# A change to a kernel

A Trainium2 kernel in Tile for eight cores. Each change is traced through the code before it is run; then its result is given, and at the end why.

## The inputs

From the reference program:

~~~python
kernel_name = 'mk_adj_resnorm_d4_adj_r2_09accc'
~~~

The reference program's inputs, by name, type and shape, before any split over the cores:

~~~text
x: bfloat16 [16, 512, 128]
adj: bfloat16 [512, 512]
L0_gnn_node_vec1: bfloat16 [512, 10]
L0_gnn_node_vec2: bfloat16 [10, 512]
L0_gnn_W: bfloat16 [896, 128]
L0_gnn_b: bfloat16 [128]
L1_gnn_W1: bfloat16 [256, 128]
L1_gnn_b1: bfloat16 [256]
L1_gnn_g1: bfloat16 [256]
L1_gnn_be1: bfloat16 [256]
L1_gnn_W2: bfloat16 [128, 256]
L1_gnn_b2: bfloat16 [128]
L1_gnn_g2: bfloat16 [128]
L1_gnn_be2: bfloat16 [128]
L2_gnn_Wg0: bfloat16 [128, 128]
L2_gnn_bg0: bfloat16 [128]
L2_gnn_Wg1: bfloat16 [128, 128]
L2_gnn_bg1: bfloat16 [128]
L2_gnn_Wih: bfloat16 [4, 512, 128]
L2_gnn_Whh: bfloat16 [4, 512, 128]
L2_gnn_bih: bfloat16 [4, 512]
L2_gnn_bhh: bfloat16 [4, 512]
L3_gnn_alpha_train: bfloat16 [512]
L3_gnn_w: bfloat16 [128, 128]
L3_gnn_d: bfloat16 [128]
L3_gnn_fc_in_w: bfloat16 [128, 128]
L3_gnn_fc_in_b: bfloat16 [128]
~~~

## The kernel

This version passes the check below. Parts that the changes do not touch are left out, as marked.

~~~python
import math
from contextlib import ExitStack
from concourse import mybir
BF = mybir.dt.bfloat16
F32 = mybir.dt.float32
I32 = mybir.dt.int32
ALU = mybir.AluOpType
ACTF = mybir.ActivationFunctionType
AX = mybir.AxisListType
def input_shard_spec():
    return {"x": (("core_a", "core_b", "hbm"), None, None)}
def kernel(tc, ins, outs):
    nc = tc.nc
    out = outs[0]
    GROUPS = [list(range(8))]
    DT = 1.0 / 8.0
    EPS = 1e-5
    S128 = math.sqrt(128.0)
    V, A, P, TE = nc.vector, nc.scalar, nc.gpsimd, nc.tensor
    mm = nc.tensor.matmul
    GATE = [2, 0, 1, 3]
    with ExitStack() as es:
        sb = es.enter_context(tc.sbuf_pool(name="sb", bufs=1))
        wk = es.enter_context(tc.sbuf_pool(name="wk", bufs=2))
        pp = es.enter_context(tc.psum_pool(name="pp", bufs=1))
        es.enter_context(tc.manual_schedule())
        cnt = [0]
        def T(shape, dt, name):
            return sb.tile(shape, dt, name=name)
        def PS(bank, shape=(128, 512), dt=F32):
            cnt[0] += 1
            return pp.tile(list(shape), dt, name="ps%d" % cnt[0], offset=2048 * bank)
# ... lines 33 to 38 left out
        W2n = T([128, 256], BF, "W2n")
        Wg0 = T([128, 128], BF, "Wg0")
        Wg1 = T([128, 128], BF, "Wg1")
        Wihn = T([128, 4, 4, 128], BF, "Wihn")
        Whhn = T([128, 3, 4, 128], BF, "Whhn")
        w3 = T([128, 128], BF, "w3")
        fc = T([128, 128], BF, "fc")
        alp = T([128, 4], BF, "alp")
        b8 = T([128, 4, 128], BF, "b8")
        cols = T([128, 12], BF, "cols")
        adjv = ins["adj"].rearrange("(p t) m -> p t m", t=4)
# ... lines 50 to 54 left out
        nc.scalar.dma_start(out=W0[:], in_=ins["L0_gnn_W"].rearrange("(k d) o -> d k o", d=128))
        A.preload_act_table_set("natural_log_exp_and_others")
        idn = T([128, 128], BF, "idn")
        ones = T([128, 128], BF, "ones")
        nones = T([128, 1], BF, "nones")
        E4 = T([128, 4, 512], BF, "E4")
        onesw = T([128, 512], BF, "onesw")
        V.memset(idn[:], 0.0)
        V.memset(onesw[:], 1.0)
        V.memset(ones[:], 1.0)
        V.memset(E4[:], 0.0)
        V.memset(nones[:], -1.0)
        V.memset(b8[:], 0.0)
        P.affine_select(out=idn[:], in_=idn[:], compare_op=ALU.not_equal, fill=1.0, base=0,
                        pattern=[[-1, 128]], channel_multiplier=1)
        Cm = T([128, 128], BF, "Cm")
        P.tensor_scalar(Cm[:], idn[:], -1.0 / 128.0, None, ALU.add)
        P.affine_select(out=E4[:], in_=E4[:], compare_op=ALU.not_equal, fill=1.0, base=0,
                        pattern=[[1, 4], [-1, 512]], channel_multiplier=4)
        def col(name, j, n=1):
            nc.sync.dma_start(out=cols[:, j:j + n], in_=ins[name][:].rearrange("(c p) -> p c", p=128))
# ... lines 76 to 95 left out
        b0c, g1c, be1c, g2c, be2c = cols[:, 0:1], cols[:, 1:3], cols[:, 3:5], cols[:, 5:6], cols[:, 6:7]
        bg0c, bg1c, d3c, fcbc = cols[:, 7:8], cols[:, 8:9], cols[:, 9:10], cols[:, 10:11]
        def bc(ap, n=128):
            return ap.to_broadcast([128, n])
        def rep4(ap, k=4):
            return ap.unsqueeze(1).to_broadcast([ap.shape[0], k, 128])
        def rb(ap):
            return ap.unsqueeze(2).to_broadcast([128, ap.shape[1], 128])
        WihT = T([128, 4, 4, 128], BF, "WihT")
        WhhT = T([128, 3, 4, 128], BF, "WhhT")
# ... lines 106 to 112 left out
        Q = T([128, 9, 128], F32, "Q")
# ... lines 114 to 116 left out
        S = T([128, 8, 128], F32, "S")
        Fb = T([128, 9, 128], F32, "Fb")
        G = T([128, 9, 128], BF, "G")
        bin9 = T([128, 9], F32, "bin9")
        bef = T([128, 9, 128], F32, "bef")
        bet = T([128, 9, 128], BF, "bet")
        ind = T([128, 4, 256], BF, "ind")
        icol = T([128, 4], BF, "icol")
        Dg0 = T([128, 128], BF, "Dg0")
        ale = T([128, 4], F32, "ale")
        alcb = T([128, 4], BF, "alcb")
        PT = T([128, 4, 512], BF, "PT")
        tmpP = T([128, 4, 512], BF, "tmpP")
        CB = [float(math.comb(8, a)) for a in range(9)]
        def f_tr(W, D, q, bank, eng):
            p = PS(bank, (128, 4, 128), BF)
            for s in range(4):
                TE.transpose(p[:, s, :], W[:, q, GATE[s], :], idn[:])
            return lambda e=eng: e(out=D[:, q], in_=p[:])
        def f_c0():
            P.tensor_copy(out=idf[:], in_=idn[:])
            P.tensor_scalar(idc[:], idf[:], 1.0 - DT, None, ALU.mult)
            P.tensor_scalar(Q[:, 0, :], idf[:], -1.0 / 128.0, None, ALU.add)
            P.tensor_scalar(S[:, 7, :], Q[:, 0, :], DT, None, ALU.mult)
            for a in range(9):
                P.memset(bin9[:, a:a + 1], CB[a])
        def f_m2():
            p = PS(2, (128, 128))
            mm(p[:], lhsT=wTf[:, 1, :], rhs=wTf[:, 0, :], start=True, stop=True)
            V.scalar_tensor_tensor(out=M1[:], in0=p[:], scalar=DT, in1=idc[:], op0=ALU.mult, op1=ALU.add)
        def f_a():
            p = PS(3, (128, 2, 128))
            mm(p[:, 0, :], lhsT=M1[:], rhs=Q[:, 0, :], start=True, stop=True, skip_group_check=True)
            mm(p[:, 1, :], lhsT=M1[:], rhs=M1[:], start=True, stop=True, skip_group_check=True)
            A.copy(out=Q[:, 1, :], in_=p[:, 0, :])
            A.copy(out=M2[:], in_=p[:, 1, :])
        def f_b():
            p = PS(0, (128, 3, 128))
            mm(p[:, 0:2, :], lhsT=M2[:], rhs=Q[:, 0:2, :], start=True, stop=True, skip_group_check=True)
            mm(p[:, 2, :], lhsT=M2[:], rhs=M2[:], start=True, stop=True, skip_group_check=True)
            A.copy(out=Q[:, 2:4, :], in_=p[:, 0:2, :])
            A.copy(out=M4[:], in_=p[:, 2, :])
        def f_c():
            p = PS(0, (128, 4, 128))
            mm(p[:], lhsT=M4[:], rhs=Q[:, 0:4, :], start=True, stop=True)
            return lambda: A.copy(out=Q[:, 4:8, :], in_=p[:])
        def f_d():
            p = PS(6, (128, 128))
            mm(p[:], lhsT=M4[:], rhs=Q[:, 4, :], start=True, stop=True)
            return lambda: V.tensor_copy(out=Q[:, 8, :], in_=p[:])
        def f_S(a, bank):
            p = PS(bank, (128, 128))
            mm(p[:], lhsT=ImM[:], rhs=S[:, a, :], start=True, stop=True)
            def ev():
                V.scalar_tensor_tensor(out=S[:, a - 1, :], in0=Q[:, 8 - a, :], scalar=DT * CB[a], in1=p[:],
                                       op0=ALU.mult, op1=ALU.add)
                if a == 1:
                    P.tensor_add(out=S[:, 0, :], in0=S[:, 0, :], in1=Q[:, 0, :])
            return ev
        def f_F(i, bank):
            p = PS(bank, (128, 3, 128))
            mm(p[:], lhsT=fcf[:], rhs=Q[:, 3 * i:3 * i + 3, :], start=True, stop=True)
            return lambda eng: eng(out=Fb[:, 3 * i:3 * i + 3, :], in_=p[:])
        def f_G(a):
            if a == 8:
                P.tensor_copy(out=G[:, 8, :], in_=Fb[:, 0, :])
            else:
                P.tensor_scalar(Fb[:, 8 - a, :], Fb[:, 8 - a, :], CB[a], None, ALU.mult)
                P.tensor_add(out=G[:, a, :], in0=Fb[:, 8 - a, :], in1=S[:, a, :])
        betc = T([128, 9], BF, "betc")
        Qb = T([128, 9, 128], BF, "Qb")
        def f_B0(bank):
            p = PS(bank, (128, 9))
            for k in range(9):
                mm(p[:, k:k + 1], lhsT=Qb[:, k, :], rhs=fcbc, start=True, stop=True, skip_group_check=True)
            return lambda: V.tensor_mul(out=betc[:], in0=p[:], in1=bin9[:])
        def f_B(i, bank, eng):
            p = PS(bank, (128, 3, 128))
            for j in range(3):
                mm(p[:, j, :], lhsT=bc(betc[:, 3 * i + j:3 * i + j + 1]), rhs=idn[:], start=True, stop=True,
                   skip_group_check=True)
            eng(out=bet[:, 3 * i:3 * i + 3, :], in_=p[:])
        def f_al():
            V.tensor_scalar(ale[:], ale[:], 1.0, None, ALU.add)
            V.reciprocal(ale[:], ale[:])
            V.tensor_scalar(alcb[:], ale[:], 0.5 * DT, None, ALU.mult)
        def f_ind():
            P.tensor_add(out=icol[:], in0=idn[:, 0:4], in1=idn[:, 4:8])
            for s in range(4):
                P.tensor_copy(out=ind[:, s, :], in_=bc(icol[:, GATE[s]:GATE[s] + 1], 256))
            P.tensor_mul(out=Dg0[:], in0=idn[:], in1=bc(bg0c))
        def f_PT(u):
            P.tensor_sub(out=tmpP[:, u, :], in0=AT[:, u, :], in1=E4[:, u, :])
            P.tensor_mul(out=PT[:, u, :], in0=tmpP[:, u, :], in1=al_bc[:])
        def warm(bank, n, w=512):
            p = PS(bank)
            for _ in range(n):
                mm(p[:, 0:w], lhsT=onesw[:, 0:128], rhs=onesw[:, 0:w], start=True, stop=True)
# ... lines 215 to 220 left out
        V.tensor_copy(out=nv1T[:], in_=p[0:10])
# ... lines 222 to 233 left out
        def expo(t):
            e = wk.tile([128, 512], BF, name="e")
            A.activation(e[:], zs[t][:], ACTF.Exp, bias=nmx[:, t:t + 1], accum_out=ssum[:, t:t + 1])
        AT = T([128, 4, 512], BF, "AT")
        pA = [PS(b, (128, 4, 128), BF) for b in (5, 6, 7, 0)]
        for t in range(4):
            for u in range(4):
                TE.transpose(pA[u][:, t, :], A_sb[:, t, u::4], idn[:])
        def evA(eng, u):
            eng(out=AT[:, u, :].rearrange("q (p t) -> q t p", t=4), in_=pA[u][:])
        expo(0)
# ... lines 245 to 256 left out
        A.copy(out=xT[:, 0, :].rearrange("q (p t) -> q t p", t=4), in_=p[:, 0])
        pxT = p
        def bcast(cl, name, bank, eng):
            p = PS(bank)
            for t in range(4):
# ... lines 262 to 268 left out
        P.tensor_add(out=wt[:, 0, :], in0=W0[:, 0, :], in1=idn[:])
        P.tensor_add(out=wt[:, 1:3, :], in0=W0[:, 1:3, :], in1=W0[:, 3:5, :])
        P.tensor_copy(out=wt[:, 3:5, :], in_=W0[:, 5:7, :])
# ... lines 272 to 276 left out
        V.tensor_reduce(out=wm[:], in_=wt[:], op=ALU.add, axis=AX.X)
        V.tensor_scalar(wm[:], wm[:], -1.0 / 128.0, None, ALU.mult)
        Wc = T([128, 5, 128], BF, "Wc")
        P.tensor_tensor(out=Wc[:], in0=wt[:], in1=rb(wm[:]), op=ALU.add)
        AE = T([128, 4, 512], BF, "AE")
# ... lines 282 to 286 left out
        V.tensor_mul(out=a4[:], in0=ssum[:], in1=rs[:])
        V.tensor_copy(out=xT[:, 1, :].rearrange("q (p t) -> q t p", t=4), in_=pxT[:, 1])
        s_bc = T([128, 512], BF, "s_bc")
# ... lines 290 to 292 left out
        A.copy(out=s_bc[:], in_=p[:])
# ... lines 294 to 309 left out
        A.copy(out=wTf[:, 0, :], in_=p_m1[:])
# ... lines 311 to 325 left out
        def l0mm(b, ks):
            for k in ks:
                for t in range(4):
                    src = xT[:, b, t::4] if k == 0 else scl[:, k - 1, b, t::4]
                    mm(pl0[b][:, t, :], lhsT=src, rhs=Wc[:, k, :], start=False, stop=(t == 3 and k == 4),
                       skip_group_check=True)
# ... lines 332 to 336 left out
        AH = T([128, 4, 512], BF, "AH")
        for u in (2, 3):
            P.tensor_mul(out=AH[:, u, :], in0=AE[:, u, :], in1=di_bc[:])
        V.tensor_mul(out=AH[:, 0:2, :], in0=AE[:, 0:2, :], in1=di_bc[:].unsqueeze(1).to_broadcast([128, 2, 512]))
        f_m2()
        P.tensor_sub(out=ImM[:], in0=idf[:], in1=M1[:])
        P.tensor_copy(out=fcf[:], in_=fc[:])
        P.tensor_copy(out=fcbf[:], in_=fcbc)
# ... lines 345 to 350 left out
        def sumsq(p, n, eng, name):
            if eng is A:
                ss = T([128, n], F32, "ss" + name)
                for t in range(n):
                    j2 = wk.tile([128, 128], BF, name="j2a")
                    A.activation(j2[:], p[:, t, :], ACTF.Square, accum_out=ss[:, t:t + 1])
                return ss[:], 1.0 / 128.0
            st = T([128, n, 6], F32, "st" + name)
            mv = T([128, n, 2], F32, "mv" + name)
            for t in range(n):
                V.bn_stats(out=st[:, t, :], in_=p[:, t, :])
            for t in range(n):
                V.bn_aggr(out=mv[:, t, :], in_=st[:, t, :])
            return mv[:, :, 1], 1.0
        def rstd_act(r, ss, scale, n, name):
            l = wk.tile([128, n], F32, name="ln" + name)
            A.activation(l[:], ss, ACTF.Ln, scale=scale, bias=EPS)
            A.activation(r, l[:], ACTF.Exp, scale=-0.5)
        r0 = [T([128, 4], F32, "rl0_%d" % b) for b in range(2)]
        rd0 = [T([128, 4], F32, "rdl0_%d" % b) for b in range(2)]
        ss = [sumsq(pl0[0], 4, A, "l0"), sumsq(pl0[1], 4, V, "l0")]
# ... lines 372 to 375 left out
        A.copy(out=W12T[:], in_=pW12[:])
# ... lines 377 to 385 left out
        st1 = T([128, 2, 2, 6], F32, "st1")
        def agg1(b, us):
            for u in us:
                mm(pag[b][:], lhsT=x1d[:, b, u, :], rhs=AH[:, u, :], start=(u == 0), stop=(u == 3))
        def w1mm(b):
            for c in range(2):
                p = PS(3 + 2 * b + c)
                mm(p[:], lhsT=W12T[:, c, :], rhs=agT[:, b, :], start=True, stop=True)
                V.bn_stats(out=st1[:, c, b, :], in_=p[:])
                h1p[b, c] = p
# ... lines 396 to 398 left out
        A.copy(out=agT[:, 0, :], in_=pag[0][:])
# ... lines 400 to 402 left out
        A.copy(out=agT[:, 1, :], in_=pag[1][:])
        evS = f_S(7, 1)
# ... lines 405 to 408 left out
        def send(snd, n, name):
            rcv = T([128, 8, n, 3], F32, name)
            with tc.collective(replica_groups=GROUPS, shared_outs=[rcv[:]], sems=1) as cc:
                inc = cc.remote_dma_broadcast_einops(rcv[:].rearrange("p r c k -> p r (c k)"),
                                                     snd[:].rearrange("p c k -> p (c k)"),
                                                     remote_sem=cc.sems[0], repeat="R p f -> S p R f")
                cc.wait_inc(cc.sems[0], inc, acquire=[rcv[:]])
            return rcv
        def bn_scale(rcv, n, gam, bet, name, mid):
            mv = T([128, n, 2], F32, name + "mv")
            for c in range(n):
                V.bn_aggr(out=mv[:, c, :], in_=rcv[:, :, c, :])
            mid()
            rstd = T([128, n], F32, name + "r")
            l = T([128, n], F32, name + "l")
            A.activation(l[:], mv[:, :, 1], ACTF.Ln, bias=EPS)
            A.activation(rstd[:], l[:], ACTF.Exp, scale=-0.5)
            sc = T([128, n], F32, name + "sc")
            nsc = T([128, n], F32, name + "nsc")
            sh = T([128, n], F32, name + "sh")
            V.scalar_tensor_tensor(out=nsc[:], in0=rstd[:], scalar=-1.0, in1=gam, op0=ALU.mult, op1=ALU.mult)
            V.tensor_mul(out=sc[:], in0=rstd[:], in1=gam)
            for c in range(n):
                V.scalar_tensor_tensor(out=sh[:, c:c + 1], in0=mv[:, c, 0:1], scalar=nsc[:, c:c + 1],
                                       in1=bet[:, c:c + 1], op0=ALU.mult, op1=ALU.add)
            return sc, sh
        rcv1 = send(snd1, 2, "rcv1")
        evS()
        f_al()
        evt0 = f_tr(Wihn, WihT, 0, 2, A.copy)
        evt1 = f_tr(Wihn, WihT, 1, 7, A.copy)
        evt0()
        f_b()
        evt1()
        evt = f_tr(Wihn, WihT, 2, 0, V.tensor_copy)
        evS = f_S(6, 7)
        al_bc, al_ev = bcast(alcb, "al_bc", 2, None)
        def mid1():
            evt()
            evS()
        sc1, sh1 = bn_scale(rcv1, 2, g1c, be1c, "e1", mid1)
        fc_ev = f_c()
        oT = T([128, 2, 512], BF, "oT")
# ... lines 452 to 455 left out
        for b in range(2):
            A.activation(hh[:, b, 0, :], h1p[b, 0][:], ACTF.Relu, bias=sh1[:, 0:1], scale=sc1[:, 0:1])
            V.tensor_scalar(hl[:, b, :], h1p[b, 1][:], sc1[:, 1:2], sh1[:, 1:2], ALU.mult, ALU.add)
            V.tensor_scalar(hh[:, b, 1, :], hl[:, b, :], 0.0, None, ALU.max)
            for c in range(2):
                mm(po[b][:], lhsT=W12T[:, 2 + c, :], rhs=hh[:, b, c, :], start=(c == 0), stop=(c == 1))
        al_ev(A.copy)
        fc_ev()
        evS = f_S(5, 0)
        for b in range(2):
            V.bn_stats(out=st2[:, b, :], in_=po[b][:])
            A.copy(out=oT[:, b, :], in_=po[b][:])
        V.bn_aggr(out=snd2[:, 0, 1:3], in_=st2[:])
        rcv2 = send(snd2, 1, "rcv2")
        evS()
        px2 = [PS(3, (128, 4, 128)), PS(4, (128, 4, 128))]
        for b in range(2):
            mm(px2[b][:], lhsT=idn[:], rhs=x1[:, b], start=True, stop=False, skip_group_check=True)
        f_tr(Whhn, WhhT, 0, 5, V.tensor_copy)()
        evS = f_S(4, 0)
        evd = f_d()
        ev0 = f_F(0, 1)
        ev1 = f_F(1, 7)
        warm(6, 2)
        sc2, sh2 = bn_scale(rcv2, 1, g2c, be2c, "e2", evS)
        ev0(A.copy)
        ev1(A.copy)
        SC = T([128, 128], BF, "SC")
        DC = T([128, 128], BF, "DC")
        V.tensor_scalar(SC[:], Cm[:], sc2[:, 0:1], None, ALU.mult)
        V.tensor_scalar(DC[:], Cm[:], sh2[:, 0:1], None, ALU.mult)
        evd()
        evS = f_S(3, 5)
        evS()
        P.tensor_copy(out=Qb[:], in_=Q[:])
        x2 = T([128, 2, 4, 128], BF, "x2")
        for b in range(2):
            for t in range(4):
                mm(px2[b][:, t, :], lhsT=oT[:, b, t::4], rhs=SC[:], start=False, stop=False, skip_group_check=True)
            mm(px2[b][:], lhsT=ones[:], rhs=rep4(DC[:]), start=False, stop=True, skip_group_check=True)
        rx = [T([128, 4], F32, "rx2_%d" % b) for b in range(2)]
        warm(0, 2)
        evS = f_S(2, 5)
        ev2 = f_F(2, 1)
        evB0 = f_B0(2)
        ssx = [sumsq(px2[0], 4, A, "x2"), sumsq(px2[1], 4, V, "x2")]
        for b in range(2):
            rstd_act(rx[b][:], *ssx[b], 4, "x2%d" % b)
            V.tensor_tensor(out=x2[:, b], in0=px2[b][:], in1=rb(rx[b][:]), op=ALU.mult)
        ev2(A.copy)
        evS()
        evB0()
        hT = T([128, 2, 512], BF, "hT")
        ag = T([128, 2, 512], BF, "ag")
        h1 = T([128, 2, 512], BF, "h1")
        gr = T([128, 2, 4, 128], BF, "gr")
        pa = [PS(7), PS(1)]
        for b in range(2):
            for u in range(4):
                mm(pa[b][:], lhsT=x2[:, b, u, :], rhs=AT[:, u, :], start=(u == 0), stop=(u == 3))
            (A.copy if b == 0 else V.tensor_copy)(out=ag[:, b, :], in_=pa[b][:])
        pb = [PS(5), PS(6)]
        for b in range(2):
            mm(pb[b][:], lhsT=Dg0[:], rhs=s_bc[:], start=True, stop=False)
            mm(pb[b][:], lhsT=Wg0[:], rhs=ag[:, b, :], start=False, stop=True)
            A.activation(h1[:, b, :], pb[b][:], ACTF.Relu)
        f_S(1, 0)()
        pc = [PS(3, (128, 4, 128)), PS(4, (128, 4, 128))]
        for b in range(2):
            mm(pc[b][:], lhsT=bc(bg1c), rhs=rep4(idn[:]), start=True, stop=False, skip_group_check=True)
            for t in range(4):
                mm(pc[b][:, t, :], lhsT=h1[:, b, t::4], rhs=Wg1[:], start=False, stop=(t == 3), skip_group_check=True)
            (A.copy if b == 0 else V.tensor_copy)(out=gr[:, b], in_=pc[b][:])
        A.preload_act_table_set("sigmoid_and_others")
        HB = T([128, 2, 512], BF, "HB")
        units = []
        for b in range(2):
            us = []
            for half in range(2):
                sl = slice(256 * half, 256 * half + 256)
                us.append(dict(q=0, k=0, n=256, x=hT[:, b, sl], dst=HB[:, b, sl], last=True))
            for q, n, e in ((1, 256, 512), (2, 170, 510), (3, 128, 512)):
                for k in range(q + 1):
                    us.append(dict(q=q, k=k, n=n, x=HB[:, b, k:e:q + 1], dst=HB[:, b, q:e:q + 1], last=(k == q)))
            units.append(us)
        NU = len(units[0])
        def pre(b, i):
            if i >= NU:
                return
            u = units[b][i]
            n, q, k = u["n"], u["q"], u["k"]
            if q == 0:
                g = PS(2 * ((2 * i + b) % 3), (128, 4, 256))
            elif q < 3:
                g = PS(2 * (2 * b + i % 2), (128, 4, 256))
            else:
                g = PS(2 * b + i % 2, (128, 4, 128))
            u["g"] = g
            s = 3 if k == 0 else 2
            for lo, hi in ((0, 4),) if q == 3 else ((0, 2), (s, 4)):
                mm(g[:, lo:hi, 0:n], lhsT=b8[:, q, :], rhs=ind[:, lo:hi, 0:n], start=True, stop=False,
                   skip_group_check=True)
            if k > 0:
                for j in range(4):
                    mm(g[:, j, 0:n], lhsT=WihT[:, q, j, :], rhs=u["x"], start=False, stop=False, skip_group_check=True)
        def rec(b, i):
            u = units[b][i]
            g, n, q, k = u["g"], u["n"], u["q"], u["k"]
            for j in ((0, 1, 2, 3) if k else (0, 1, 3)):
                if k:
                    mm(g[:, j, 0:n], lhsT=WhhT[:, q - 1, j, :], rhs=units[b][i - 1]["h"], start=False,
                       stop=True, skip_group_check=True)
                else:
                    mm(g[:, j, 0:n], lhsT=WihT[:, q, j, :], rhs=u["x"], start=False, stop=True, skip_group_check=True)
        def gates(b, i):
            u = units[b][i]
            g, n, k = u["g"], u["n"], u["k"]
            gt = wk.tile([128, 256], BF, name="gt%d" % b)
            sg = wk.tile([128, 3, 256], BF, name="sg%d" % b)
            u["sg"] = sg
            A.activation(gt[:, 0:n], g[:, 0, 0:n], ACTF.Tanh)
            e = 3 if k else 2
            A.activation(sg[:, 0:e - 1, 0:n], g[:, 1:e, 0:n], ACTF.Sigmoid)
            c = wk.tile([128, 256], BF, name="c%d" % b)
            u["c"] = c
            if k:
                fcv = wk.tile([128, 256], BF, name="fc%d" % b)
                V.tensor_mul(out=c[:, 0:n], in0=sg[:, 0, 0:n], in1=gt[:, 0:n])
                V.tensor_mul(out=fcv[:, 0:n], in0=sg[:, 1, 0:n], in1=units[b][i - 1]["c"][:, 0:n])
                V.tensor_add(out=c[:, 0:n], in0=c[:, 0:n], in1=fcv[:, 0:n])
            else:
                V.tensor_mul(out=c[:, 0:n], in0=sg[:, 0, 0:n], in1=gt[:, 0:n])
        def outp(b, i, part=None):
            u = units[b][i]
            g, n = u["g"], u["n"]
            sg = u["sg"]
            if part != 1:
                A.activation(sg[:, 2, 0:n], g[:, 3, 0:n], ACTF.Sigmoid)
            if part == 0:
                return
            tcn = wk.tile([128, 256], BF, name="tc%d" % b)
            A.activation(tcn[:, 0:n], u["c"][:, 0:n], ACTF.Tanh)
            if u["last"]:
                V.tensor_mul(out=u["dst"], in0=sg[:, 2, 0:n], in1=tcn[:, 0:n])
            else:
                h = wk.tile([128, 256], BF, name="h%d" % b)
                V.tensor_mul(out=h[:, 0:n], in0=sg[:, 2, 0:n], in1=tcn[:, 0:n])
                u["h"] = h[:, 0:n]
        x3 = T([128, 2, 4, 128], BF, "x3")
        x3T = T([128, 2, 4, 128], BF, "x3T")
        mh = T([128, 8], F32, "mh")
        P.memset(mh[:], -0.5)
        st3 = T([128, 2, 4, 6], F32, "st3")
        mv3 = T([128, 2, 4, 2], F32, "mv3")
        ve3 = T([128, 2, 4], F32, "ve3")
        r3 = T([128, 2, 4], F32, "r3")
        p3 = {}
        def l_mm(b, ts, bank):
            p3[b, ts] = PS(bank, (128, len(ts), 128))
            for i, t in enumerate(ts):
                p = p3[b, ts][:, i, :]
                mm(p, lhsT=idn[:], rhs=x2[:, b, t, :], start=(i == 0), stop=False, skip_group_check=True)
                mm(p, lhsT=HB[:, b, t::4], rhs=Cm[:], start=False, stop=(i == len(ts) - 1), skip_group_check=True)
        def l_st(b, ts, t):
            V.bn_stats(out=st3[:, b, t, :], in_=p3[b, ts][:, t - ts[0], :])
        def l_ag(b, t):
            V.bn_aggr(out=mv3[:, b, t, :], in_=st3[:, b, t, :])
        def l_no(b, ts, t):
            V.tensor_scalar(x3[:, b, t, :], p3[b, ts][:, t - ts[0], :], r3[:, b, t:t + 1], None, ALU.mult)
        def l_tr(b, ts, bank, eng):
            p = PS(bank, (128, len(ts), 128), BF)
            for i, t in enumerate(ts):
                TE.transpose(p[:, i, :], x3[:, b, t, :], idn[:])
            eng(out=x3T[:, b, ts[0]:ts[-1] + 1, :], in_=p[:])
        T012, T3 = (0, 1, 2), (3,)
        VC = V.tensor_copy
        def fl(i, pos):
            if pos == 0:
                if i == 7:
                    l_mm(0, T012, 6)
                    l_mm(1, T012, 7)
                elif i == 8:
                    l_st(1, T012, 0)
                elif i == 10:
                    l_no(0, T012, 2)
                    l_no(1, T012, 0)
            else:
                if i == 7:
                    for t in T012:
                        l_st(0, T012, t)
                    f_B(0, 5, VC)
                elif i == 8:
                    l_st(1, T012, 1)
                    l_st(1, T012, 2)
                    for b in range(2):
                        for t in T012:
                            l_ag(b, t)
                    P.tensor_scalar(ve3[:, :, 0:3], mv3[:, :, 0:3, 1], EPS, None, ALU.add)
                    P.tensor_tensor(out=r3[:, :, 0:3], in0=ve3[:, :, 0:3],
                                    in1=mh[:, 0:6].rearrange("p (b t) -> p b t", b=2), op=ALU.pow)
                    f_B(1, 5, VC)
                elif i == 9:
                    l_no(0, T012, 0)
                    l_no(0, T012, 1)
                    f_B(2, 5, VC)
        for u in range(4):
            f_PT(u)
        for a in range(8, -1, -1):
            f_G(a)
        pre(0, 0)
        pre(0, 1)
        pre(1, 0)
        pe = [PS(6), PS(7)]
        for b in range(2):
            for u in range(4):
                mm(pe[b][:], lhsT=gr[:, b, u, :], rhs=AT[:, u, :], start=(u == 0), stop=(u == 3))
            if b == 0:
                A.activation(hT[:, b, :], pe[b][:], ACTF.Relu)
            else:
                V.tensor_scalar(hT[:, b, :], pe[b][:], 0.0, None, ALU.max)
        order = [(0, 0), (0, 1), (1, 0), (1, 1)]
        for b, i in order[:3]:
            rec(b, i)
        e1 = f_tr(Wihn, WihT, 3, 6, VC)
        e2 = f_tr(Whhn, WhhT, 1, 7, VC)
        for j, (b, i) in enumerate(order):
            gates(b, i)
            outp(b, i, part=0)
            if j == 0:
                e1()
                pre(1, 1)
                rec(1, 1)
                e3 = f_tr(Whhn, WhhT, 2, 6, VC)
                warm(7, 5)
            if j == 1:
                e2()
            if j > 0:
                outp(*order[j - 1], part=1)
            if j == 2:
                e3()
                pre(0, 2)
            if j == 3:
                rec(0, 2)
        outp(1, 1, part=1)
        pre(1, 2)
        for i in range(2, NU):
            if i > 2:
                rec(0, i)
            gates(0, i)
            rec(1, i)
            gates(1, i)
            pre(0, i + 1)
            pre(1, i + 1)
            fl(i, 0)
            outp(0, i)
            outp(1, i)
            fl(i, 1)
        A.preload_act_table_set("natural_log_exp_and_others")
        l_tr(0, T012, 6, VC)
        l_mm(0, T3, 4)
        l_mm(1, T3, 5)
        warm(3, 3)
        l_st(0, T3, 3)
        l_st(1, T3, 3)
        l_ag(0, 3)
        l_ag(1, 3)
        l_no(1, T012, 1)
        l_no(1, T012, 2)
        A.activation(ve3[:, :, 3], mv3[:, :, 3, 1], ACTF.Ln, bias=EPS)
        A.activation(r3[:, :, 3], ve3[:, :, 3], ACTF.Exp, scale=-0.5)
        l_no(0, T3, 3)
        l_no(1, T3, 3)
        l_tr(1, T012, 7, A.copy)
        l_tr(0, T3, 6, A.copy)
        l_tr(1, T3, 7, A.copy)
        fin = T([128, 2, 4, 128], BF, "fin")
        every = T([128, 8, 2, 4, 128], BF, "every")
        outv = out.rearrange("(r b) (p t) d -> b p r t d", b=2, t=4)
        for b in range(2):
            Zp = None
            for a in range(8, -1, -1):
                base = 4 * b + 2 * (a % 2)
                ps = [PS(base + h, (128, 2, 128)) for h in range(2)]
                def tl(t):
                    return ps[t // 2][:, t % 2, :]
                for t in range(4):
                    mm(tl(t), lhsT=x3T[:, b, t, :], rhs=G[:, a, :], start=(t % 2 == 0), stop=(a == 8),
                       skip_group_check=True)
                if a < 8:
                    order = [(u, t) for u in (0, 1) for t in range(3)]
                    order += [(u, t) for u in (2, 3) for t in range(2)]
                    order += [(u, 2) for u in (2, 3)] + [(u, 3) for u in range(4)]
                    for u, t in order:
                        mm(tl(t), lhsT=PT[:, u, t::4], rhs=Zp[:, u, :], start=False, stop=(u == 3),
                           skip_group_check=True)
                Z = wk.tile([128, 4, 128], BF if a > 0 else F32, name="Z%d" % (a > 0))
                for h in range(2):
                    V.tensor_tensor(out=Z[:, 2 * h:2 * h + 2, :], in0=ps[h][:], in1=rep4(bet[:, 8 - a, :], 2), op=ALU.add)
                Zp = Z
            sf = T([128, 4], F32, "sf%d" % b)
            rf = T([128, 4], F32, "rf%d" % b)
            for t in range(4):
                j2 = wk.tile([128, 128], BF, name="j3%d" % (t % 2))
                if t < 2:
                    A.activation(j2[:], Zp[:, t, :], ACTF.Square, accum_out=sf[:, t:t + 1])
                else:
                    V.scalar_tensor_tensor(out=j2[:], in0=Zp[:, t, :], scalar=1.0, in1=Zp[:, t, :], op0=ALU.mult,
                                           op1=ALU.mult, accum_out=sf[:, t:t + 1])
            rstd_act(rf[:], sf[:], 1.0 / 128.0, 4, "f")
            for t in range(4):
                if t < 2:
                    V.tensor_scalar(fin[:, b, t, :], Zp[:, t, :], rf[:, t:t + 1], None, ALU.mult)
                else:
                    A.mul(fin[:, b, t, :], Zp[:, t, :], rf[:, t:t + 1])
            with tc.collective(replica_groups=GROUPS, shared_outs=[every[:, :, b]], sems=1) as cc:
                inc = cc.remote_dma_broadcast_einops(every[:, :, b].rearrange("p r t d -> p r (t d)"),
                                                     fin[:, b].rearrange("p t d -> p (t d)"),
                                                     remote_sem=cc.sems[0], repeat="R p f -> S p R f")
                cc.wait_inc(cc.sems[0], inc, acquire=[every[:, :, b]])
            for hf in range(2):
                rr = slice(4 * hf, 4 * hf + 4)
                (nc.sync if hf == 0 or b == 0 else nc.scalar).dma_start(out=outv[b][:, rr], in_=every[:, rr, b])
~~~

## The check

Each version is built for the chip and then run in the instruction-level simulator with its race detector on. The run must end, and the outputs must be finite and agree with the reference within bounds. A version can fail by a data race, a semaphore race, a deadlock, NaN or inf, wrong values, a read of memory that it has not written, or a refusal by the build. The simulator fills memory that was never written with NaN and refuses most reads of bytes that still belong to an earlier tile. Tile gives a tile its slot at its first write; tiles of one tag take their slots in the order in which the code first writes them, while other ready work may be reordered; a deadlock over slots is found when the kernel is built.

## Change 1, to the kernel above

~~~diff
--- before.py
+++ after.py
@@ -18,7 +18,7 @@
     S128 = math.sqrt(128.0)
     V, A, P, TE = nc.vector, nc.scalar, nc.gpsimd, nc.tensor
     mm = nc.tensor.matmul
-    GATE = [2, 0, 1, 3]
+    GATE = [0, 1, 2, 3]
     with ExitStack() as es:
         sb = es.enter_context(tc.sbuf_pool(name="sb", bufs=1))
         wk = es.enter_context(tc.sbuf_pool(name="wk", bufs=2))
@@ -476,8 +476,11 @@
         evd = f_d()
         ev0 = f_F(0, 1)
         ev1 = f_F(1, 7)
-        warm(6, 2)
-        sc2, sh2 = bn_scale(rcv2, 1, g2c, be2c, "e2", evS)
+        evt = f_tr(Wihn, WihT, 3, 2, V.tensor_copy)
+        def mid2():
+            evS()
+            evt()
+        sc2, sh2 = bn_scale(rcv2, 1, g2c, be2c, "e2", mid2)
         ev0(A.copy)
         ev1(A.copy)
         SC = T([128, 128], BF, "SC")
@@ -494,8 +497,9 @@
                 mm(px2[b][:, t, :], lhsT=oT[:, b, t::4], rhs=SC[:], start=False, stop=False, skip_group_check=True)
             mm(px2[b][:], lhsT=ones[:], rhs=rep4(DC[:]), start=False, stop=True, skip_group_check=True)
         rx = [T([128, 4], F32, "rx2_%d" % b) for b in range(2)]
-        warm(0, 2)
         evS = f_S(2, 5)
+        evt1 = f_tr(Whhn, WhhT, 1, 0, V.tensor_copy)
+        evt2 = f_tr(Whhn, WhhT, 2, 7, V.tensor_copy)
         ev2 = f_F(2, 1)
         evB0 = f_B0(2)
         ssx = [sumsq(px2[0], 4, A, "x2"), sumsq(px2[1], 4, V, "x2")]
@@ -503,31 +507,46 @@
             rstd_act(rx[b][:], *ssx[b], 4, "x2%d" % b)
             V.tensor_tensor(out=x2[:, b], in0=px2[b][:], in1=rb(rx[b][:]), op=ALU.mult)
         ev2(A.copy)
+        A.preload_act_table_set("sigmoid_and_others")
         evS()
         evB0()
+        evt1()
+        evt2()
+        VC = V.tensor_copy
         hT = T([128, 2, 512], BF, "hT")
+        HB = T([128, 2, 512], BF, "HB")
         ag = T([128, 2, 512], BF, "ag")
         h1 = T([128, 2, 512], BF, "h1")
         gr = T([128, 2, 4, 128], BF, "gr")
-        pa = [PS(7), PS(1)]
-        for b in range(2):
+        gp = {}
+        def evac(b, dst, src, relu):
+            if b == 0:
+                A.activation(dst, src, ACTF.Relu) if relu else A.copy(out=dst, in_=src)
+            else:
+                V.tensor_scalar(dst, src, 0.0, None, ALU.max) if relu else VC(out=dst, in_=src)
+        def g1(b, us, bank):
+            if us[0] == 0:
+                gp[b] = PS(bank)
+            for u in us:
+                mm(gp[b][:], lhsT=x2[:, b, u, :], rhs=AT[:, u, :], start=(u == 0), stop=(u == 3))
+            if us[-1] == 3:
+                evac(b, ag[:, b, :], gp[b][:], False)
+        def g2(b, bank):
+            p = PS(bank)
+            mm(p[:], lhsT=Dg0[:], rhs=s_bc[:], start=True, stop=False)
+            mm(p[:], lhsT=Wg0[:], rhs=ag[:, b, :], start=False, stop=True)
+            evac(b, h1[:, b, :], p[:], True)
+        def g3(b, bank):
+            p = PS(bank, (128, 4, 128))
+            mm(p[:], lhsT=bc(bg1c), rhs=rep4(idn[:]), start=True, stop=False, skip_group_check=True)
+            for t in range(4):
+                mm(p[:, t, :], lhsT=h1[:, b, t::4], rhs=Wg1[:], start=False, stop=(t == 3), skip_group_check=True)
+            evac(b, gr[:, b], p[:], False)
+        def g4(b, bank):
+            p = PS(bank)
             for u in range(4):
-                mm(pa[b][:], lhsT=x2[:, b, u, :], rhs=AT[:, u, :], start=(u == 0), stop=(u == 3))
-            (A.copy if b == 0 else V.tensor_copy)(out=ag[:, b, :], in_=pa[b][:])
-        pb = [PS(5), PS(6)]
-        for b in range(2):
-            mm(pb[b][:], lhsT=Dg0[:], rhs=s_bc[:], start=True, stop=False)
-            mm(pb[b][:], lhsT=Wg0[:], rhs=ag[:, b, :], start=False, stop=True)
-            A.activation(h1[:, b, :], pb[b][:], ACTF.Relu)
-        f_S(1, 0)()
-        pc = [PS(3, (128, 4, 128)), PS(4, (128, 4, 128))]
-        for b in range(2):
-            mm(pc[b][:], lhsT=bc(bg1c), rhs=rep4(idn[:]), start=True, stop=False, skip_group_check=True)
-            for t in range(4):
-                mm(pc[b][:, t, :], lhsT=h1[:, b, t::4], rhs=Wg1[:], start=False, stop=(t == 3), skip_group_check=True)
-            (A.copy if b == 0 else V.tensor_copy)(out=gr[:, b], in_=pc[b][:])
-        A.preload_act_table_set("sigmoid_and_others")
-        HB = T([128, 2, 512], BF, "HB")
+                mm(p[:], lhsT=gr[:, b, u, :], rhs=AT[:, u, :], start=(u == 0), stop=(u == 3))
+            evac(b, hT[:, b, :], p[:], True)
         units = []
         for b in range(2):
             us = []
@@ -539,71 +558,72 @@
                     us.append(dict(q=q, k=k, n=n, x=HB[:, b, k:e:q + 1], dst=HB[:, b, q:e:q + 1], last=(k == q)))
             units.append(us)
         NU = len(units[0])
+        def slots(k):
+            return ((0, 0), (1, 1), (2, 2), (3, 3)) if k else ((0, 0), (1, 3), (2, 2))
         def pre(b, i):
             if i >= NU:
                 return
             u = units[b][i]
             n, q, k = u["n"], u["q"], u["k"]
-            if q == 0:
-                g = PS(2 * ((2 * i + b) % 3), (128, 4, 256))
-            elif q < 3:
-                g = PS(2 * (2 * b + i % 2), (128, 4, 256))
+            if q < 3:
+                g = PS(4 * b + 2 * (i % 2), (128, 4, 256))
             else:
-                g = PS(2 * b + i % 2, (128, 4, 128))
+                g = PS(4 * b + i % 2, (128, 4, 128))
             u["g"] = g
-            s = 3 if k == 0 else 2
-            for lo, hi in ((0, 4),) if q == 3 else ((0, 2), (s, 4)):
-                mm(g[:, lo:hi, 0:n], lhsT=b8[:, q, :], rhs=ind[:, lo:hi, 0:n], start=True, stop=False,
+            if k:
+                parts = ((slice(0, 4), slice(0, 4)),) if q == 3 else ((slice(0, 2), slice(0, 2)), (slice(2, 4), slice(2, 4)))
+            elif q == 3:
+                parts = ((slice(0, 2), slice(0, 4, 3)), (slice(2, 3), slice(2, 3)))
+            else:
+                parts = ((slice(0, 2), slice(0, 4, 3)), (slice(2, 3), slice(2, 3)))
+            for m, (d, s) in enumerate(parts):
+                mm(g[:, d, 0:n], lhsT=b8[:, q, :], rhs=ind[:, s, 0:n], start=(m == 0 or q < 3), stop=False,
                    skip_group_check=True)
             if k > 0:
-                for j in range(4):
-                    mm(g[:, j, 0:n], lhsT=WihT[:, q, j, :], rhs=u["x"], start=False, stop=False, skip_group_check=True)
+                for j, w in slots(k):
+                    mm(g[:, j, 0:n], lhsT=WihT[:, q, w, :], rhs=u["x"], start=False, stop=False, skip_group_check=True)
         def rec(b, i):
             u = units[b][i]
             g, n, q, k = u["g"], u["n"], u["q"], u["k"]
-            for j in ((0, 1, 2, 3) if k else (0, 1, 3)):
+            for j, w in slots(k):
                 if k:
-                    mm(g[:, j, 0:n], lhsT=WhhT[:, q - 1, j, :], rhs=units[b][i - 1]["h"], start=False,
+                    mm(g[:, j, 0:n], lhsT=WhhT[:, q - 1, w, :], rhs=units[b][i - 1]["h"], start=False,
                        stop=True, skip_group_check=True)
                 else:
-                    mm(g[:, j, 0:n], lhsT=WihT[:, q, j, :], rhs=u["x"], start=False, stop=True, skip_group_check=True)
+                    mm(g[:, j, 0:n], lhsT=WihT[:, q, w, :], rhs=u["x"], start=False, stop=True, skip_group_check=True)
         def gates(b, i):
             u = units[b][i]
             g, n, k = u["g"], u["n"], u["k"]
             gt = wk.tile([128, 256], BF, name="gt%d" % b)
             sg = wk.tile([128, 3, 256], BF, name="sg%d" % b)
-            u["sg"] = sg
-            A.activation(gt[:, 0:n], g[:, 0, 0:n], ACTF.Tanh)
-            e = 3 if k else 2
-            A.activation(sg[:, 0:e - 1, 0:n], g[:, 1:e, 0:n], ACTF.Sigmoid)
+            u["o"] = sg[:, 2 if k else 1, 0:n]
+            A.activation(sg[:, 0:2, 0:n], g[:, 0:2, 0:n], ACTF.Sigmoid)
+            A.activation(gt[:, 0:n], g[:, 2, 0:n], ACTF.Tanh)
             c = wk.tile([128, 256], BF, name="c%d" % b)
             u["c"] = c
             if k:
                 fcv = wk.tile([128, 256], BF, name="fc%d" % b)
+                V.tensor_mul(out=fcv[:, 0:n], in0=sg[:, 1, 0:n], in1=units[b][i - 1]["c"][:, 0:n])
                 V.tensor_mul(out=c[:, 0:n], in0=sg[:, 0, 0:n], in1=gt[:, 0:n])
-                V.tensor_mul(out=fcv[:, 0:n], in0=sg[:, 1, 0:n], in1=units[b][i - 1]["c"][:, 0:n])
                 V.tensor_add(out=c[:, 0:n], in0=c[:, 0:n], in1=fcv[:, 0:n])
             else:
                 V.tensor_mul(out=c[:, 0:n], in0=sg[:, 0, 0:n], in1=gt[:, 0:n])
-        def outp(b, i, part=None):
+        def outp(b, i):
             u = units[b][i]
             g, n = u["g"], u["n"]
-            sg = u["sg"]
-            if part != 1:
-                A.activation(sg[:, 2, 0:n], g[:, 3, 0:n], ACTF.Sigmoid)
-            if part == 0:
-                return
+            if u["k"]:
+                A.activation(u["o"], g[:, 3, 0:n], ACTF.Sigmoid)
             tcn = wk.tile([128, 256], BF, name="tc%d" % b)
             A.activation(tcn[:, 0:n], u["c"][:, 0:n], ACTF.Tanh)
             if u["last"]:
-                V.tensor_mul(out=u["dst"], in0=sg[:, 2, 0:n], in1=tcn[:, 0:n])
+                V.tensor_mul(out=u["dst"], in0=u["o"], in1=tcn[:, 0:n])
             else:
                 h = wk.tile([128, 256], BF, name="h%d" % b)
-                V.tensor_mul(out=h[:, 0:n], in0=sg[:, 2, 0:n], in1=tcn[:, 0:n])
+                V.tensor_mul(out=h[:, 0:n], in0=u["o"], in1=tcn[:, 0:n])
                 u["h"] = h[:, 0:n]
         x3 = T([128, 2, 4, 128], BF, "x3")
         x3T = T([128, 2, 4, 128], BF, "x3T")
-        mh = T([128, 8], F32, "mh")
+        mh = T([128, 4], F32, "mh")
         P.memset(mh[:], -0.5)
         st3 = T([128, 2, 4, 6], F32, "st3")
         mv3 = T([128, 2, 4, 2], F32, "mv3")
@@ -611,162 +631,67 @@
         r3 = T([128, 2, 4], F32, "r3")
         p3 = {}
         def l_mm(b, ts, bank):
-            p3[b, ts] = PS(bank, (128, len(ts), 128))
+            p = PS(bank, (128, len(ts), 128))
             for i, t in enumerate(ts):
-                p = p3[b, ts][:, i, :]
-                mm(p, lhsT=idn[:], rhs=x2[:, b, t, :], start=(i == 0), stop=False, skip_group_check=True)
-                mm(p, lhsT=HB[:, b, t::4], rhs=Cm[:], start=False, stop=(i == len(ts) - 1), skip_group_check=True)
-        def l_st(b, ts, t):
-            V.bn_stats(out=st3[:, b, t, :], in_=p3[b, ts][:, t - ts[0], :])
-        def l_ag(b, t):
-            V.bn_aggr(out=mv3[:, b, t, :], in_=st3[:, b, t, :])
-        def l_no(b, ts, t):
-            V.tensor_scalar(x3[:, b, t, :], p3[b, ts][:, t - ts[0], :], r3[:, b, t:t + 1], None, ALU.mult)
+                p3[b, t] = p[:, i, :]
+                mm(p[:, i, :], lhsT=idn[:], rhs=x2[:, b, t, :], start=(i == 0), stop=False, skip_group_check=True)
+                mm(p[:, i, :], lhsT=HB[:, b, t::4], rhs=Cm[:], start=False, stop=(i == len(ts) - 1),
+                   skip_group_check=True)
+        def l_st(b, ts):
+            for t in ts:
+                V.bn_stats(out=st3[:, b, t, :], in_=p3[b, t])
+        def l_ag(b, ts):
+            for t in ts:
+                V.bn_aggr(out=mv3[:, b, t, :], in_=st3[:, b, t, :])
+            sl = slice(ts[0], ts[-1] + 1)
+            P.tensor_scalar(ve3[:, b, sl], mv3[:, b, sl, 1], EPS, None, ALU.add)
+            P.tensor_tensor(out=r3[:, b, sl], in0=ve3[:, b, sl], in1=mh[:, 0:len(ts)], op=ALU.pow)
+        def l_no(b, ts):
+            for t in ts:
+                V.tensor_scalar(x3[:, b, t, :], p3[b, t], r3[:, b, t:t + 1], None, ALU.mult)
         def l_tr(b, ts, bank, eng):
             p = PS(bank, (128, len(ts), 128), BF)
             for i, t in enumerate(ts):
                 TE.transpose(p[:, i, :], x3[:, b, t, :], idn[:])
-            eng(out=x3T[:, b, ts[0]:ts[-1] + 1, :], in_=p[:])
-        T012, T3 = (0, 1, 2), (3,)
-        VC = V.tensor_copy
-        def fl(i, pos):
-            if pos == 0:
-                if i == 7:
-                    l_mm(0, T012, 6)
-                    l_mm(1, T012, 7)
-                elif i == 8:
-                    l_st(1, T012, 0)
-                elif i == 10:
-                    l_no(0, T012, 2)
-                    l_no(1, T012, 0)
-            else:
-                if i == 7:
-                    for t in T012:
-                        l_st(0, T012, t)
-                    f_B(0, 5, VC)
-                elif i == 8:
-                    l_st(1, T012, 1)
-                    l_st(1, T012, 2)
-                    for b in range(2):
-                        for t in T012:
-                            l_ag(b, t)
-                    P.tensor_scalar(ve3[:, :, 0:3], mv3[:, :, 0:3, 1], EPS, None, ALU.add)
-                    P.tensor_tensor(out=r3[:, :, 0:3], in0=ve3[:, :, 0:3],
-                                    in1=mh[:, 0:6].rearrange("p (b t) -> p b t", b=2), op=ALU.pow)
-                    f_B(1, 5, VC)
-                elif i == 9:
-                    l_no(0, T012, 0)
-                    l_no(0, T012, 1)
-                    f_B(2, 5, VC)
-        for u in range(4):
-            f_PT(u)
-        for a in range(8, -1, -1):
-            f_G(a)
-        pre(0, 0)
-        pre(0, 1)
-        pre(1, 0)
-        pe = [PS(6), PS(7)]
-        for b in range(2):
-            for u in range(4):
-                mm(pe[b][:], lhsT=gr[:, b, u, :], rhs=AT[:, u, :], start=(u == 0), stop=(u == 3))
-            if b == 0:
-                A.activation(hT[:, b, :], pe[b][:], ACTF.Relu)
-            else:
-                V.tensor_scalar(hT[:, b, :], pe[b][:], 0.0, None, ALU.max)
-        order = [(0, 0), (0, 1), (1, 0), (1, 1)]
-        for b, i in order[:3]:
-            rec(b, i)
-        e1 = f_tr(Wihn, WihT, 3, 6, VC)
-        e2 = f_tr(Whhn, WhhT, 1, 7, VC)
-        for j, (b, i) in enumerate(order):
-            gates(b, i)
-            outp(b, i, part=0)
-            if j == 0:
-                e1()
-                pre(1, 1)
-                rec(1, 1)
-                e3 = f_tr(Whhn, WhhT, 2, 6, VC)
-                warm(7, 5)
-            if j == 1:
-                e2()
-            if j > 0:
-                outp(*order[j - 1], part=1)
-            if j == 2:
-                e3()
-                pre(0, 2)
-            if j == 3:
-                rec(0, 2)
-        outp(1, 1, part=1)
-        pre(1, 2)
-        for i in range(2, NU):
-            if i > 2:
-                rec(0, i)
-            gates(0, i)
-            rec(1, i)
-            gates(1, i)
-            pre(0, i + 1)
-            pre(1, i + 1)
-            fl(i, 0)
-            outp(0, i)
-            outp(1, i)
-            fl(i, 1)
-        A.preload_act_table_set("natural_log_exp_and_others")
-        l_tr(0, T012, 6, VC)
-        l_mm(0, T3, 4)
-        l_mm(1, T3, 5)
-        warm(3, 3)
-        l_st(0, T3, 3)
-        l_st(1, T3, 3)
-        l_ag(0, 3)
-        l_ag(1, 3)
-        l_no(1, T012, 1)
-        l_no(1, T012, 2)
-        A.activation(ve3[:, :, 3], mv3[:, :, 3, 1], ACTF.Ln, bias=EPS)
-        A.activation(r3[:, :, 3], ve3[:, :, 3], ACTF.Exp, scale=-0.5)
-        l_no(0, T3, 3)
-        l_no(1, T3, 3)
-        l_tr(1, T012, 7, A.copy)
-        l_tr(0, T3, 6, A.copy)
-        l_tr(1, T3, 7, A.copy)
+            return lambda: eng(out=x3T[:, b, ts[0]:ts[-1] + 1, :], in_=p[:])
         fin = T([128, 2, 4, 128], BF, "fin")
         every = T([128, 8, 2, 4, 128], BF, "every")
         outv = out.rearrange("(r b) (p t) d -> b p r t d", b=2, t=4)
-        for b in range(2):
-            Zp = None
-            for a in range(8, -1, -1):
-                base = 4 * b + 2 * (a % 2)
-                ps = [PS(base + h, (128, 2, 128)) for h in range(2)]
-                def tl(t):
-                    return ps[t // 2][:, t % 2, :]
-                for t in range(4):
-                    mm(tl(t), lhsT=x3T[:, b, t, :], rhs=G[:, a, :], start=(t % 2 == 0), stop=(a == 8),
+        Zs = {}
+        def h_mm(b, a):
+            base = 4 * b + 2 * (a % 2)
+            ps = [PS(base + h, (128, 2, 128)) for h in range(2)]
+            def tl(t):
+                return ps[t // 2][:, t % 2, :]
+            if a == 0:
+                for h in range(2):
+                    mm(ps[h][:], lhsT=bc(betc[:, 8:9]), rhs=rep4(idn[:], 2), start=True, stop=False,
                        skip_group_check=True)
-                if a < 8:
-                    order = [(u, t) for u in (0, 1) for t in range(3)]
-                    order += [(u, t) for u in (2, 3) for t in range(2)]
-                    order += [(u, 2) for u in (2, 3)] + [(u, 3) for u in range(4)]
-                    for u, t in order:
-                        mm(tl(t), lhsT=PT[:, u, t::4], rhs=Zp[:, u, :], start=False, stop=(u == 3),
-                           skip_group_check=True)
-                Z = wk.tile([128, 4, 128], BF if a > 0 else F32, name="Z%d" % (a > 0))
-                for h in range(2):
-                    V.tensor_tensor(out=Z[:, 2 * h:2 * h + 2, :], in0=ps[h][:], in1=rep4(bet[:, 8 - a, :], 2), op=ALU.add)
-                Zp = Z
-            sf = T([128, 4], F32, "sf%d" % b)
-            rf = T([128, 4], F32, "rf%d" % b)
             for t in range(4):
-                j2 = wk.tile([128, 128], BF, name="j3%d" % (t % 2))
-                if t < 2:
-                    A.activation(j2[:], Zp[:, t, :], ACTF.Square, accum_out=sf[:, t:t + 1])
-                else:
-                    V.scalar_tensor_tensor(out=j2[:], in0=Zp[:, t, :], scalar=1.0, in1=Zp[:, t, :], op0=ALU.mult,
-                                           op1=ALU.mult, accum_out=sf[:, t:t + 1])
-            rstd_act(rf[:], sf[:], 1.0 / 128.0, 4, "f")
-            for t in range(4):
-                if t < 2:
-                    V.tensor_scalar(fin[:, b, t, :], Zp[:, t, :], rf[:, t:t + 1], None, ALU.mult)
-                else:
-                    A.mul(fin[:, b, t, :], Zp[:, t, :], rf[:, t:t + 1])
+                mm(tl(t), lhsT=x3T[:, b, t, :], rhs=G[:, a, :], start=(t % 2 == 0 and a > 0), stop=(a == 8),
+                   skip_group_check=True)
+            if a < 8:
+                order = [(u, t) for u in (0, 1) for t in range(3)]
+                order += [(u, t) for u in (2, 3) for t in range(2)]
+                order += [(u, 2) for u in (2, 3)] + [(u, 3) for u in range(4)]
+                for u, t in order:
+                    mm(tl(t), lhsT=PT[:, u, t::4], rhs=Zs[b][:, u, :], start=False, stop=(u == 3),
+                       skip_group_check=True)
+            return ps
+        def h_ev(b, a, ps):
+            Z = wk.tile([128, 4, 128], BF, name="Z%d" % b)
+            for h in range(2):
+                V.tensor_tensor(out=Z[:, 2 * h:2 * h + 2, :], in0=ps[h][:], in1=rep4(bet[:, 8 - a, :], 2), op=ALU.add)
+            Zs[b] = Z
+        def h_step(b, a):
+            h_ev(b, a, h_mm(b, a))
+        def final(b):
+            ps = h_mm(b, 0)
+            ss = [sumsq(ps[0], 2, A, "f0%d" % b), sumsq(ps[1], 2, V, "f1%d" % b)]
+            for h in range(2):
+                rf = T([128, 2], F32, "rf%d%d" % (b, h))
+                rstd_act(rf[:], *ss[h], 2, "f%d" % h)
+                V.tensor_tensor(out=fin[:, b, 2 * h:2 * h + 2, :], in0=ps[h][:], in1=rb(rf[:]), op=ALU.mult)
             with tc.collective(replica_groups=GROUPS, shared_outs=[every[:, :, b]], sems=1) as cc:
                 inc = cc.remote_dma_broadcast_einops(every[:, :, b].rearrange("p r t d -> p r (t d)"),
                                                      fin[:, b].rearrange("p t d -> p (t d)"),
@@ -775,3 +700,108 @@
             for hf in range(2):
                 rr = slice(4 * hf, 4 * hf + 4)
                 (nc.sync if hf == 0 or b == 0 else nc.scalar).dma_start(out=outv[b][:, rr], in_=every[:, rr, b])
+        for u in range(4):
+            f_PT(u)
+        for a in range(8, 0, -1):
+            f_G(a)
+        T012, T3 = (0, 1, 2), (3,)
+        R4 = (0, 1, 2, 3)
+        g1(0, R4, 6)
+        f_B(0, 5, VC)
+        f_B(1, 1, VC)
+        f_B(2, 2, VC)
+        g2(0, 3)
+        f_S(1, 0)()
+        f_G(0)
+        g1(1, (0, 1), 5)
+        g3(0, 4)
+        pre(0, 0)
+        g1(1, (2, 3), 5)
+        pre(0, 1)
+        g4(0, 7)
+        g2(1, 4)
+        rec(0, 0)
+        rec(0, 1)
+        gates(0, 0)
+        gates(0, 1)
+        g3(1, 6)
+        outp(0, 0)
+        pre(0, 2)
+        outp(0, 1)
+        g4(1, 7)
+        pre(1, 0)
+        rec(0, 2)
+        pre(0, 3)
+        gates(0, 2)
+        rec(1, 0)
+        pre(1, 1)
+        rec(1, 1)
+        gates(1, 0)
+        outp(0, 2)
+        gates(1, 1)
+        outp(1, 0)
+        rec(0, 3)
+        pre(0, 4)
+        gates(0, 3)
+        outp(1, 1)
+        pre(1, 2)
+        outp(0, 3)
+        for i in range(4, NU):
+            j = i - 2
+            rec(0, i)
+            gates(0, i)
+            rec(1, j)
+            gates(1, j)
+            pre(0, i + 1)
+            pre(1, j + 1)
+            if i == 8:
+                l_mm(0, T012, 2)
+            if i == 10:
+                l_no(0, (2,))
+                ev = l_tr(0, T012, 3, VC)
+            outp(0, i)
+            outp(1, j)
+            if i == 8:
+                l_st(0, T012)
+            if i == 9:
+                l_ag(0, T012)
+                l_no(0, (0, 1))
+        l_mm(0, T3, 2)
+        ev()
+        l_st(0, T3)
+        l_ag(0, T3)
+        rec(1, 9)
+        gates(1, 9)
+        pre(1, 10)
+        l_no(0, T3)
+        l_mm(1, T012, 6)
+        ev = l_tr(0, T3, 3, A.copy)
+        outp(1, 9)
+        ev()
+        rec(1, 10)
+        gates(1, 10)
+        z = h_mm(0, 8)
+        h_ev(0, 8, z)
+        l_st(1, T012)
+        l_ag(1, T012)
+        outp(1, 10)
+        z = h_mm(0, 7)
+        l_mm(1, T3, 7)
+        l_st(1, T3)
+        h_ev(0, 7, z)
+        l_ag(1, T3)
+        z = h_mm(0, 6)
+        A.preload_act_table_set("natural_log_exp_and_others")
+        l_no(1, T012)
+        h_ev(0, 6, z)
+        z = h_mm(0, 5)
+        l_no(1, T3)
+        h_ev(0, 5, z)
+        ev = l_tr(1, R4, 6, A.copy)
+        ev()
+        for a in range(4, 0, -1):
+            h_step(0, a)
+        final(0)
+        for a in range(8, 0, -1):
+            h_step(1, a)
+        final(1)
~~~

### Trace

**1. Hunks, in order.**
- `GATE` becomes `[0, 1, 2, 3]`; it feeds `f_tr` and `f_ind`.
- `warm(6, 2)` goes. `f_tr(Wihn, WihT, 3, 2, ...)` enters on bank 2, evacuated in `mid2`.
- `warm(0, 2)` goes. `f_tr(Whhn, WhhT, 1, 0)` and `f_tr(Whhn, WhhT, 2, 7)` enter.
- The sigmoid preload moves up. The graph layers become `g1`..`g4` with banks as arguments.
- `pre`/`rec` get `slots(k)`, new banks `4 * b + ...` and new bias parts; `gates`/`outp` use `u["o"]`.
- `mh` shrinks to 4 columns. The `l_*` helpers work per batch, and `fl` goes.
- The Horner loop becomes `h_mm`/`h_ev`/`final`. `Z` is always BF, tags `Z0`/`Z1`; `a == 0` is read straight from PSUM.
- A new hand-ordered schedule is appended.

**2. Gate order.** Old slots were g, i, f, o; new ones are i, f, g, o. `f_tr` reads `W[:, q, GATE[s], :]` and `ind[:, s]` copies `icol[:, GATE[s]]`, so weights and bias move together. For k=0, `slots` gives (0,0), (1,3), (2,2): i, o, g. The bias takes `ind[:, slice(0, 4, 3)]`, indices 0 and 3, into slots 0:2, and index 2 into slot 2. `gates` takes the sigmoid of slots 0:2, so `sg[:, 1]` is o, and `u["o"] = sg[:, 2 if k else 1, 0:n]` picks it. For k>0 the sigmoid yields i and f, and `outp` fills `sg[:, 2]` from slot 3. `fcv` uses `sg[:, 1]`, which is f. All agree.

**3. Accumulate flags in `pre`.** For q<3, `g` is 4×256 fp32, two banks, slots 0-1 and 2-3; each part has `start=True` in its own bank. For q=3 all slots share one bank: k=0 has two parts, start only at m=0, and the second part finds its bits clear and overwrites, as the Trainium skill's PSUM page describes. A second start there would clear bits and be harmful; `(m == 0 or q < 3)` prevents it. Slot 3 for k=0 is never written and never read. The widest output is 2×256 or 4×128 = 512 columns.

**4. Early banks.** Bank 2: `al_bc` is evacuated by `al_ev`, then `evt`, then `f_B0(2)`. Bank 0: `f_S(4, 0)` is read in `mid2`, then `evt1`'s tile, then `f_S(1, 0)`. Bank 7: `f_F(1, 7)` is read by `ev1`, then `evt2`'s tile. Where `po` lies is left out; `f_F` on banks 1 and 7 is unchanged. Does `mid2` see the right `evS`? It is called inside `bn_scale` while `evS` is still `f_S(4, 0)`, so yes. V's evacuations wait only on work issued earlier.

**5. Graph section.** Bank 6: `g1(0)` after `evd`. Banks 5, 1, 2: `f_B` after `evS`, `ev2`, `evB0`. Bank 3: `g2(0)` after px2[0]'s last read. `g1(1, (0, 1), 5)` follows the VC read of `f_B(0, 5)`. `g3(0, 4)` follows px2[1]. `pre(0, 0)` takes banks 0-1 after `f_S(1, 0)()` and `f_B(1, 1)`; `pre(0, 1)` takes 2-3 after `f_B(2, 2)` and `g2(0, 3)`. Bank 5's group stays open across `g3` and `pre(0, 0)`, which touch banks 4, 0 and 1 only, so its bits survive. `g4(0, 7)`, `g2(1, 4)`, `g3(1, 6)`, `g4(1, 7)` each follow an evacuation. `pre(1, 0)` takes 4-5 after both V reads; `pre(1, 1)` takes 6-7 likewise.

**6. LSTM units, batch 0.** Banks for i=2..10: 0-1, 2-3, 0-1, 2-3, 0-1, 1, 0, 1, 0. The doubtful trip is i=6: `pre(0, 7)` writes bank 1 before `outp(0, 6)` reads slot 3 there. TE waits for A's sigmoid. A's earlier work is `gates(1, 4)`, which needs `rec(1, 4)`, already ahead of `pre(0, 7)` on TE. There is no cycle. Batch 1 repeats this at i=8, j=6: `pre(1, 7)` on bank 5 waits for `outp(1, 6)`; A's work before that is `outp(0, 8)`, fed by `rec(0, 8)` ahead on TE.

**7. HB reads.** `pre(0, 3)` reads HB after `outp(0, 1)`; `pre(0, 5)` after `outp(0, 3)`; `pre(0, 8)`, at i=7, after `outp(0, 6)`. k=0 inputs are read only in `rec`: `rec(0, 4)` and `rec(0, 7)` come after those same writes. Batch 1 lags by two trips in the same order. `l_mm(0, T012, 2)` at i=8 reads columns 0..2 mod 4; q=3 writes only `HB[:, b, 3:512:4]`, so these are final since i=6. `l_mm(0, T3, 2)` comes after `outp(0, 10)`, and `l_mm(1, T3, 7)` after `outp(1, 10)`.

**8. Rotating tags, two slots.** `gates(0, 2)` takes the `sg0` slot of unit 0, whose last reader `outp(0, 0)` is earlier; `gates(0, 3)` follows `outp(0, 1)`. For batch 1, `gates(1, 2)` follows both `outp(1, 0)` and `outp(1, 1)`. `h0`: unit 5 reuses unit 2's slot, read by `rec(0, 3)`. `c` is read by the next `gates` and its own `outp`, both before the second-next `gates`. `Z0`: Z(6) takes Z(8)'s slot, read in `h_mm(0, 7)`, ahead of `h_mm(0, 6)`.

**9. Tail banks.** Bank 2: T012 tile (last read `l_no(0, (2,))`), then T3, then `h_mm(0, 7)`. Bank 3: `l_tr` T012 read by `ev()`, T3 read by A, then `h_mm(0, 7)`. Banks 0 and 1 are free for `h_mm(0, 8)` after units 10 and 9. Banks 6 and 7 were last held by unit (1, 5). `l_tr(1, R4, 6)` follows `l_no(1, T012)`. `h_mm(1, a)` uses 4-7 after that. Could V and TE lock? `l_st(1, T3)` waits on `l_mm(1, T3, 7)`, behind `h_mm(0, 7)`, which needs `h_ev(0, 8)`; that stands earlier on V. It runs through.

**10. Statistics and tables.** `l_ag` reads `mh[:, 0:3]` or `mh[:, 0:1]`, inside 4 columns. Sigmoid and tanh share one set per the skill's ScalarE page; the natural-log preload comes after `outp(1, 10)`, the last user. Later batch-1 normalisation uses the P-engine `pow`.

**11. `final`.** The old code took plain mean squares; V's half now takes `bn_stats` variance. Is the row mean zero? `Q[:, 0]` is the centering matrix, later Q are products on its left, so row sums of Q, S, Fb and G vanish; `betc` also sums to zero across features. Only bf16 residue remains, so the two agree. The constant enters as `bc(betc[:, 8:9])` against `rep4(idn[:], 2)`, giving betc[n, 8], equal to `bet[:, 8]`. With `a == 0` it alone starts the bank and x3T matmuls accumulate. `ps[0]` and `ps[1]` lie in different banks, so A and V do not collide; the later V read of `ps[0]` follows `rf`.

**12. Names and space.** `VC`, `T012`, `HB`, `Zs` are set before use. `f_G(0)` follows `f_S(1, 0)()`. Tags `ssf00`, `stf10`, `rf00` and the rest are distinct. Wk loses the F32 `Z` and `j3` tiles.

**13. Weighing.** No fault emerged. The riskiest new access is `pre(1, 7)` on bank 5 while unit (1, 6) is live; it closes on the release by `A.activation(u["o"], g[:, 3, 0:n], ACTF.Sigmoid)`, whose inputs precede it on TE. The remaining doubt is left-out uses of `GATE` and the `po` banks. The forecast is a pass.

Verdict before the run: it passes the check (chance of passing: 83 in 100).

### Result

The version passed the check.

## Why change 1 passed

A near version read memory that it had not written, or went out of bounds:

~~~text
concourse.bass_interp.WorkerFailure: Worker process crashed during simulation: 1 (exit code 1), 2 (exit code 1), 3 (exit code 1), 4 (exit code 1), 5 (exit code 1), 6 (exit code 1), 7 (exit code 1), 8 (exit code 1)
Worker 1 raised RuntimeError: Attempt to read data for sbuf tensor S_180 (id: 41) accessed memory that's uninitialized
(The other workers' errors are in this exception's `raised`, and on stderr.)
~~~

From that version to this one:

~~~diff
--- before.py
+++ after.py
@@ -703,5 +703,5 @@
         for u in range(4):
             f_PT(u)
-        for a in range(8, -1, -1):
+        for a in range(8, 0, -1):
             f_G(a)
         T012, T3 = (0, 1, 2), (3,)
@@ -713,4 +713,5 @@
         g2(0, 3)
         f_S(1, 0)()
+        f_G(0)
         g1(1, (0, 1), 5)
         g3(0, 4)
~~~

`f_G(0)` is where the near version broke the order. For a=0 it executes `P.tensor_add(out=G[:, a, :], in0=Fb[:, 8 - a, :], in1=S[:, a, :])`, so it reads `S[:, 0, :]`. In the printed code that slice gets its first value only from the evacuation of `f_S(1, 0)`: V writes `S[:, a - 1, :]` with a=1, then P adds `Q[:, 0, :]`.

The previous kernel called `f_S(1, 0)()` in the graph section, well before `for a in range(8, -1, -1):`. Change 1 moves that call behind `g2(0, 3)`, after the loop. It therefore ends the loop at 1 and issues `f_G(0)` just after the call. The other trips, a=8 to 1, read `Fb` and at most `S[:, 1]` to `S[:, 7]`, all produced earlier.

The near version kept the full range, so its a=0 trip read S before the call. Its message names "sbuf tensor S_180" and "uninitialized", which fits that slice; the message gives no index, but the two versions differ only in where `f_G(0)` is issued, and `f_G(0)` reads no other slice of S. The rule comes from the check: a version can fail by a read of memory that it has not written. Dependencies cannot help when the writer comes later in the code.

On a chip. No chip run of this version is shown, and a pass in the simulator leaves that open.

The trace in hindsight. The forecast was right. Step 12 decided it with "`f_G(0)` follows `f_S(1, 0)()`", though it did not name `S[:, 0, :]` or its two writers, and step 13 ranked `pre(1, 7)` on bank 5 as the riskiest access instead.

Step 10 is false in "Later batch-1 normalisation uses the P-engine `pow`". Both batch-1 `pow` instructions, from `l_ag(1, T012)` and `l_ag(1, T3)`, stand before the natural-log preload; after it come the V multiplies of `l_no` and, in `final(1)`, the Ln and Exp of `rstd_act` on A, with no `pow`.

The recounted banks, unit numbers, tag slots and column counts hold. The pass settles, for the check, the doubts of step 13 over left-out uses of `GATE` and the `po` banks; step 4 rested on those banks too.

To carry over. When a change moves the call that evacuates a slice's only printed producer, list each loop trip that reads the slice and check that it is issued after the moved call. Splitting the last trip off the loop, as here for `f_G(0)`, can be the sign of such a dependency.
